# A change to a kernel

A Trainium2 kernel in Tile for eight cores. Each change is traced through the code before it is run; then its result is given, and at the end why.

## The inputs

From the reference program:

~~~python
kernel_name = 'mk_adj_resnorm_d1_adj_r2_f5d0a5'
_drawn_inputs = setup_float32
def setup_float32(seed: int=0):
    np.random.seed(seed)
    _w = jnp.asarray
    def _rec_inputs():
        import jax
        import jax.numpy as jnp
        _gk = jax.random.key(0)
        x = 7.22e-05 + 1 * jax.random.normal(jax.random.fold_in(_gk, 1), (8, 2048, 128), jnp.float32)
        _a = jax.random.bernoulli(jax.random.fold_in(_gk, 2), 0.00195312, (2048, 2048))
        _a = jnp.logical_or(_a, jnp.swapaxes(_a, -1, -2))
        _a = jnp.logical_or(_a, jnp.eye(2048, dtype=bool))
        _af = _a.astype(jnp.float32)
        _af = _af * jax.random.uniform(jax.random.fold_in(_gk, 3), (2048, 2048), jnp.float32, 0.05, 0.119748)
        adj = _af
        return (x, adj)
    x, adj = _rec_inputs()
    def _L0_gnn_setup():
        import jax, jax.numpy as jnp
        import numpy as np
        B, N, F_IN, F_OUT = (8, 2048, 128, 128)
        key = jax.random.key(0)
        k1, k2, k3 = jax.random.split(key, 3)
        H = jax.random.normal(k1, (B, N, F_IN), dtype=jnp.float32)
        W = jax.random.normal(k2, (F_IN, F_OUT), dtype=jnp.float32) * (1.0 / np.sqrt(F_IN))
        A = jax.random.normal(k3, (N, N), dtype=jnp.float32) * (1.414 * np.sqrt(2.0 / (N + N)))
        return {'H': H, 'W': W, 'A': A}
    _L0_gnn_all = _L0_gnn_setup()
    _L0_gnn_in = {k: v for k, v in _L0_gnn_all.items() if k in ('W',)}
    del _L0_gnn_all
    return {'x': x, 'adj': adj, 'L0_gnn_W': _L0_gnn_in['W']}
def setup_float32(seed=0):
    import zlib
    import numpy as np
    out = dict(_drawn_inputs(seed))
    spreads = {}
    factors = {}
    for name, (base, spread) in spreads.items():
        noise = np.random.default_rng([zlib.crc32(name.encode()), seed]).standard_normal(out[name].shape)
        drawn = base * np.exp(spread * noise) if base else spread * noise
        out[name] = jnp.asarray(drawn.astype(out[name].dtype))
    for name, factor in factors.items():
        out[name] = (out[name] * factor).astype(out[name].dtype)
    return out
def setup_inputs():
    return {k: jnp.asarray(v).astype(jnp.bfloat16) for k, v in setup_float32(0).items()}
~~~

## The kernel

This version passes the check below.

~~~python
from concourse import bass, mybir
from concourse.libnrt import (
    CoreAddress,
    get_dma_mask_from_physical,
    logical_to_physical_core_id,
)
from concourse.masks import make_identity
BF = mybir.dt.bfloat16
F32 = mybir.dt.float32
ACT = mybir.ActivationFunctionType
ALU = mybir.AluOpType
AX = mybir.AxisListType
ET = mybir.EngineType
P, K, NB, B, F, J = 128, 16, 256, 8, 128, 2
EPS = 1e-5
FMAX = 3.4028234663852886e38
PARTS = [[(0, 4)], [(4, 8)], [(8, 12), (12, 16)]]
KP = [(c[0][0], c[-1][1]) for c in PARTS]
LAST = len(PARTS) - 1
ON_ACT = [[0, 1], [4, 7], [8, 9, 10, 12, 13]]
def input_shard_spec():
    return {}
def kernel(tc, ins, outs):
    nc = tc.nc
    x, adj, w = ins["x"], ins["adj"], ins["L0_gnn_W"]
    out = outs[0]
    groups = [list(range(8))]
    sync_dep = mybir.DependencyInfo(mybir.DependencyClass.Sync, mybir.DependencyReason.DATA)
    nosync_dep = mybir.DependencyInfo(mybir.DependencyClass.NoSync, mybir.DependencyReason.DATA)
    with (
        tc.sbuf_pool(name="sb", bufs=1) as sb,
        tc.sbuf_pool(name="wk", bufs=3) as wk,
        tc.psum_pool(name="pz", bufs=1) as pz,
        tc.psum_pool(name="po", bufs=4) as po,
    ):
        dall = [sb.tile([P, 8, k1 - k0], F32, name=f"dall{i}") for i, (k0, k1) in enumerate(KP)]
        cuts = [[(1, 8)]] * (B - 1) + [[(1, 4), (4, 8)]]
        recv = [[sb.tile([P, r1 - r0, J * F], BF, name=f"recv{b}_{r0}") for r0, r1 in cuts[b]] for b in range(B)]
        with (
            tc.collective(
                replica_groups=groups,
                shared_outs=[d[:] for d in dall] + [r[:] for rr in recv for r in rr],
                sems=len(KP) + 1 + B,
            ) as cc,
            tc.manual_schedule(engines={ET.PE, ET.SP, ET.DVE, ET.Activation, ET.Pool}),
        ):
            osem = cc.sems[len(KP) :]
            ones = sb.tile([P, NB], BF, name="ones")
            nc.vector.memset(ones[:], 1.0)
            nc.scalar.preload_act_table(ACT.Sqrt)
            def mrows(i):
                return slice(KP[i][0] * P, KP[i][1] * P)
            arow = [[sb.tile([P, (k1 - k0) * P], BF, name=f"arow{i}{j}") for j in range(J)] for i, (k0, k1) in enumerate(KP)]
            acol = [[sb.tile([P, k1 - k0, NB], BF, name=f"acol{k0}") for k0, k1 in ch] for ch in PARTS]
            xown = [sb.tile([P, 4, J * F], BF, name=f"xown{h}") for h in range(2)]
            def load_rows(i, n0):
                lds = [
                    nc.sync.dma_start(out=arow[i][j][:], in_=adj[n0 + j * P : n0 + j * P + P, mrows(i)])
                    for j in range(J)
                ]
                return lds[0]
            def load_cols(i, n0):
                kb, ke = KP[i]
                cols = adj[mrows(i), n0 : n0 + NB].rearrange("(g p k) n -> g p k n", p=P, k=4)
                for g, t in enumerate(acol[i]):
                    yield nc.sync.dma_start(out=t[:], in_=cols[g])
            xt = [[None] * B for _ in PARTS]
            xtile = [[None] * B for _ in PARTS]
            for i, (kb, ke) in enumerate(KP):
                for b in range(B):
                    xtile[i][b] = sb.tile([P, (ke - kb) * F], BF, name=f"x{i}_{b}")
                    xt[i][b] = xtile[i][b][:].rearrange("p (k f) -> p k f", f=F)
            def load_x(i, b):
                kb, ke = KP[i]
                return nc.sync.dma_start(
                    out=xtile[i][b][:].rearrange("p (g c) -> p g c", c=4 * F),
                    in_=x[b, mrows(i), :].rearrange("(g p k) f -> p g (k f)", p=P, k=4),
                )
            wt = sb.tile([P, F], BF, name="wt")
            behind0, behind2 = [], []
            for arm in tc.SwitchCoreId([ET.SP], n=512):
                n0 = (arm.logical % 8) * NB
                load_rows(0, n0)
                list(load_cols(0, n0))
                load_rows(1, n0)
                list(load_cols(1, n0))
                for b in range(3):
                    load_x(0, b)
            for arm in tc.SwitchCoreId([ET.SP], n=512):
                n0 = (arm.logical % 8) * NB
                behind0.append(load_rows(2, n0))
                load_x(0, 3)
                for b, ld in enumerate(load_cols(2, n0)):
                    load_x(0, 4 + b)
            load_x(0, 6)
            load_x(1, 0)
            load_x(1, 1)
            nc.sync.dma_start(out=wt[:], in_=w[:, :])
            load_x(1, 2)
            behind2.append(load_x(1, 3))
            for b in range(4, B - 1):
                load_x(1, b)
            def load_last():
                for arm in tc.SwitchCoreId([ET.SP], n=512):
                    c = arm.logical % 8
                    own = x[:, c * NB : (c + 1) * NB, :].rearrange("b (q e) f -> q b (e f)", e=J)
                    g = c // 2
                    src = dgs[g][:, 0:4] if g < 2 else dgs[2][:, (g - 2) * 4 : (g - 1) * 4]
                    src = src[(c % 2) * 64 : (c % 2) * 64 + 64]
                    for h in range(2):
                        nc.sync.dma_start(out=dn[h::2, :], in_=src[:, 2 * h : 2 * h + 2])
                    load_x(2, 0)
                    nc.sync.dma_start(out=xown[0][:], in_=own[:, 0:4])
                    load_x(2, 1)
                    load_x(2, 2)
                    load_x(2, 3)
                    nc.sync.dma_start(out=xown[1][:], in_=own[:, 4:8])
                load_x(2, 4)
            ident = sb.tile([P, P], BF, name="ident")
            make_identity(nc, ident[:])
            def warm(n):
                t = po.tile([P, 512], F32, name="warm", tag="o")
                for _ in range(n):
                    nc.tensor.matmul(
                        t[:, 0:NB], lhsT=ones[:, 0:P], rhs=ones[:], start=True, stop=True, skip_group_check=True
                    )
            zz = [pz.tile([P, 2, NB], F32, name=f"zz{i}") for i in range(4)]
            S, G = [None] * K, [None] * K
            dpart = [sb.tile([P, k1 - k0], F32, name=f"dpart{i}") for i, (k0, k1) in enumerate(KP)]
            def transposes(i):
                kb, ke = KP[i]
                tp = [po.tile([P, 4, NB], BF, name=f"tp{k0}", tag="o") for k0, _ in PARTS[i]]
                yield tp
                for j in range(J):
                    for t, (k0, k1) in zip(tp, PARTS[i]):
                        for k in range(k0, k1):
                            nc.tensor.transpose(
                                t[:, k - k0, j * P : (j + 1) * P],
                                arow[i][j][:, (k0 - kb) * P + k - k0 : (k1 - kb) * P : 4],
                                ident[:],
                            )
                    yield
            def add_half(t, c, raw, a):
                return nc.vector.tensor_tensor(
                    out=raw[:, a : a + 2], in0=t[:, a : a + 2], in1=c[:, a : a + 2], op=ALU.add
                )
            def relu_sums(i, k0, k1, raw):
                first = last = None
                for k in range(k0, k1):
                    S[k] = stile[k // 4][:, k % 4]
                    acc = dpart[i][:, k - KP[i][0] : k - KP[i][0] + 1]
                    if k in ON_ACT[i]:
                        nc.scalar.activation(out=S[k], in_=raw[:, k % 4], func=ACT.Relu, accum_out=acc)
                    else:
                        last = nc.vector.tensor_scalar(
                            out=S[k], in0=raw[:, k % 4], scalar1=0.0, scalar2=None, op0=ALU.max, op1=ALU.add,
                            accum_out=acc,
                        )
                        first = first or last
                return first, last
            stile = [sb.tile([P, 4, NB], BF, name=f"S{g}") for g in range(K // 4)]
            def new_raw():
                return wk.tile([P, 4, NB], BF, name="raw")
            def exchange(i):
                inc = cc.remote_dma_broadcast_einops(
                    dall[i][:], dpart[i][:], remote_sem=cc.sems[i], repeat="R p f -> S p R f"
                )
                cc.wait_inc(cc.sems[i], inc, acquire=[dall[i][:]])
            dgs = [sb.tile([P, ke - kb], F32, name=f"dg{i}") for i, (kb, ke) in enumerate(KP)]
            drs = [sb.tile([P, ke - kb], F32, name=f"dr{i}") for i, (kb, ke) in enumerate(KP)]
            dn = sb.tile([P, J], F32, name="dn")
            dds = [sb.tile([P, ke - kb], F32, name=f"dd{i}") for i, (kb, ke) in enumerate(KP)]
            def scale_root(i):
                dg = dgs[i]
                nc.vector.tensor_reduce(out=dg[:], in_=dall[i][:].rearrange("p r k -> p k r"), axis=AX.X, op=ALU.add)
                nc.vector.scalar_tensor_tensor(
                    out=dg[:], in0=dg[:], scalar=0.0, in1=dg[:], op0=ALU.is_le, op1=ALU.add
                )
                nc.scalar.sqrt(drs[i][:], dg[:])
            def scale_head(i):
                nc.vector.reciprocal(dds[i][:], drs[i][:])
            def scale_tail(i, ks):
                for k in ks:
                    G[k] = sb.tile([P, NB], BF, name=f"G{k}")
                    dd = dds[i][:, k - KP[i][0] : k - KP[i][0] + 1]
                    if k % 3 == 2:
                        nc.scalar.activation(out=G[k][:], in_=S[k], func=ACT.Copy, scale=dd)
                    else:
                        nc.vector.tensor_scalar(out=G[k][:], in0=S[k], scalar1=dd, scalar2=None, op0=ALU.mult)
            def gemm(i, b, ks=None):
                kb, ke = KP[i]
                z = zz[b % 4][:, b // 4]
                for k in ks or range(kb, ke):
                    nc.tensor.matmul(
                        z, lhsT=xt[i][b][:, k - kb], rhs=G[k][:], start=k == 0 and b < 4, stop=False,
                        skip_group_check=True,
                    )
            def half_gemm(e, k0, k1):
                for i, (kb, ke) in enumerate(KP):
                    for k in range(max(k0, kb), min(k1, ke)):
                        nc.tensor.matmul(
                            zl[e], lhsT=xt[i][B - 1][:, k - kb], rhs=G[k][:, e::2], start=False, stop=False,
                            skip_group_check=True,
                        )
            if True:
                warm(10)
                t0 = transposes(0)
                tp0 = next(t0)
                list(t0)
                warm(6)
                raw = new_raw()
                add_half(tp0[0], acol[0][0], raw, 0)
                add_half(tp0[0], acol[0][0], raw, 2)
                gate, _ = relu_sums(0, 0, 4, raw)
                for ld in behind0:
                    tc.add_manual_dep(ld.ins, gate.ins.name, sync_dep, reason="loads behind the exchange")
                exchange(0)
                t1 = transposes(1)
                tp1 = next(t1)
                list(t1)
                raw = new_raw()
                add_half(tp1[0], acol[1][0], raw, 0)
                add_half(tp1[0], acol[1][0], raw, 2)
                relu_sums(1, 4, 7, raw)
                scale_root(0)
                relu_sums(1, 7, 8, raw)
                scale_head(0)
                scale_tail(0, range(4))
                exchange(1)
                t2 = transposes(2)
                tp2 = next(t2)
                for b in range(3):
                    gemm(0, b)
                next(t2)
                gemm(0, 3)
                next(t2)
                for b in range(4, B - 1):
                    gemm(0, b)
                scale_root(1)
                scale_head(1)
                scale_tail(1, range(4, 8))
                raws = [new_raw() for _ in tp2]
                add_half(tp2[0], acol[2][0], raws[0], 0)
                add_half(tp2[0], acol[2][0], raws[0], 2)
                relu_sums(2, 8, 12, raws[0])
                add_half(tp2[1], acol[2][1], raws[1], 0)
                gate = add_half(tp2[1], acol[2][1], raws[1], 2)
                relu_sums(2, 12, 16, raws[1])
                for ld in behind2:
                    tc.add_manual_dep(ld.ins, gate.ins.name, sync_dep, reason="loads behind the exchange")
                exchange(2)
                for b in range(B - 1):
                    gemm(1, b)
                zl = [None, zz[3][:, 1, 0:P]]
                scale_root(2)
                load_last()
                scale_head(2)
                scale_tail(2, range(8, 16))
                dns = sb.tile([P, J], F32, name="dns")
                nc.scalar.sqrt(dns[:], dn[:])
                epsd = sb.tile([P, J], F32, name="epsd")
                xs = [sb.tile([P, 4, J * F], BF, name=f"xs{h}") for h in range(2)]
                def neg_own(h, b0, b1):
                    for e in range(J):
                        sl = slice(e * F, (e + 1) * F)
                        nc.vector.tensor_scalar(
                            out=xs[h][:, b0:b1, sl], in0=xown[h][:, b0:b1, sl], scalar1=dns[:, e : e + 1], scalar2=-1.0,
                            op0=ALU.mult, op1=ALU.mult,
                        )
                neg_own(0, 0, 1)
                nc.vector.tensor_scalar(out=epsd[:], in0=dn[:], scalar1=EPS, scalar2=None, op0=ALU.mult)
                neg_own(0, 1, 4)
            def ship(done):
                for arm in tc.SwitchCoreId([ET.Pool, ET.SP], n=512):
                    base = arm.logical - arm.logical % 8
                    rank = arm.logical % 8
                    phys0 = logical_to_physical_core_id(base, arm.node_id_4)
                    me = arm.pa.phys % 128
                    mask = get_dma_mask_from_physical(me, phys0)
                    for b, rows in enumerate(done):
                        dst = out[b].rearrange("(r q e) o -> q r (e o)", r=8, e=J)
                        if len(rows) == 1:
                            rows[0].normalise_on_pool()
                            parts, own = [(rows[0].ob[:], slice(0, J * F))], rows[0].ob[:]
                        else:
                            parts = [(r.ob, slice(e * F, (e + 1) * F)) for e, r in enumerate(rows)]
                            own = oblast[:]
                        for h, (r0, r1) in enumerate(cuts[b]):
                            sem = osem[b + h]
                            if r0 <= rank < r1:
                                for o_ap, r_sl in parts:
                                    cc.remote_dma(
                                        recv[b][h][:, rank - r0, r_sl], o_ap, remote_sem=sem,
                                        pid=CoreAddress.from_physical(phys0).pnc, routing_id=arm.pa.rid,
                                        dma_engine_mask=mask,
                                    )
                            if rank == 0:
                                if h == 0:
                                    nc.sync.dma_start(out=dst[:, 0], in_=own)
                                count = 0
                                for r_ in range(r0, r1):
                                    src = logical_to_physical_core_id(base + r_, arm.node_id_4)
                                    count += len(parts) * bin(get_dma_mask_from_physical(src, me)).count("1")
                                cc.wait_inc(sem, count, acquire=[recv[b][h][:]])
                                nc.sync.dma_start(out=dst[:, r0:r1], in_=recv[b][h][:])
            oblast = sb.tile([P, J * F], BF, name="oblast")
            class Rows:
                def __init__(self, b, z, es):
                    self.b, self.es, self.ne = b, es, len(es)
                    self.y = wk.tile([P, NB], BF, name="y")[:, 0 : P * self.ne]
                    nc.scalar.mul(self.y, z, -1.0)
                def scores(self):
                    b, es, ne = self.b, self.es, self.ne
                    o = po.tile([P, 4, F], F32, name="o", tag="o")
                    for i in range(ne):
                        nc.tensor.matmul(
                            o[:, i], lhsT=self.y[:, i::ne], rhs=wt[:], start=True, stop=True, skip_group_check=True
                        )
                    self.u = sb.tile([P, ne, F], F32, name=f"u{b}_{es[0]}")
                    nc.vector.scalar_tensor_tensor(
                        out=self.u[:, 0:ne], in0=o[:, 0:ne], scalar=0.0,
                        in1=xs[b // 4][:, b % 4, es[0] * F : (es[-1] + 1) * F].rearrange("p (e f) -> p e f", f=F),
                        op0=ALU.max, op1=ALU.subtract,
                    )
                def stats(self):
                    self.st = [wk.tile([P, 6], F32, name=f"st{i}") for i in range(self.ne)]
                    for i in range(self.ne):
                        nc.vector.bn_stats(out=self.st[i][:], in_=self.u[:, i])
                def aggregate(self):
                    self.mv = wk.tile([P, J, 2], F32, name="mv")
                    for i in range(self.ne):
                        nc.vector.bn_aggr(out=self.mv[:, i], in_=self.st[i][:])
                    if self.ne == J:
                        self.nm = sb.tile([P, J], F32, name=f"nm{self.b}")
                        nc.vector.tensor_scalar(
                            out=self.nm[:], in0=self.mv[:, :, 0], scalar1=-1.0, scalar2=None, op0=ALU.mult
                        )
                def roots(self):
                    self.sd = wk.tile([P, J], F32, name="sd")
                    for i, e in enumerate(self.es):
                        nc.scalar.activation(
                            out=self.sd[:, i : i + 1], in_=self.mv[:, i, 1:2], func=ACT.Sqrt, bias=epsd[:, e : e + 1]
                        )
                def reciprocals(self):
                    self.rs = sb.tile([P, J], F32, name=f"rs{self.b}_{self.es[0]}")
                    nc.vector.reciprocal(self.rs[:, 0 : self.ne], self.sd[:, 0 : self.ne])
                    if self.ne == J and self.b >= 2:
                        self.nb = sb.tile([P, 1], F32, name=f"nb{self.b}")
                        nc.vector.tensor_tensor(out=self.nb[:], in0=self.nm[:, 0:1], in1=self.rs[:, 0:1], op=ALU.mult)
                def normalise(self):
                    ne, u, mv, rs = self.ne, self.u, self.mv, self.rs
                    if ne == J:
                        ob = self.ob = sb.tile([P, J * F], BF, name=f"ob{self.b}")
                    else:
                        ob = self.ob = oblast[:, self.es[0] * F : (self.es[0] + 1) * F]
                    if ne == J and self.b >= 2:
                        self.done = nc.scalar.activation(
                            out=ob[:, 0:F], in_=u[:, 0], func=ACT.Identity, scale=rs[:, 0:1], bias=self.nb[:]
                        )
                    else:
                        self.done = nc.vector.tensor_scalar(
                            out=ob[:, 0:F], in0=u[:, 0], scalar1=mv[:, 0, 0:1], scalar2=rs[:, 0:1],
                            op0=ALU.subtract, op1=ALU.mult,
                        )
                def normalise_on_pool(self):
                    nc.gpsimd.tensor_scalar(
                        out=self.ob[:, F : 2 * F], in0=self.u[:, 1], scalar1=self.nm[:, 1:2], scalar2=self.rs[:, 1:2],
                        op0=ALU.add, op1=ALU.mult,
                    )
            done_rows = [[] for _ in range(B)]
            late_loads = {1: [(2, 5), (2, 6)], 2: [(0, 7), (1, 7)], 3: [(2, 7)]}
            dones = {}
            def step(prev, b, z, es):
                cur = Rows(b, z, es)
                done_rows[b].append(cur)
                if prev:
                    prev.roots()
                early, done = prev if b == 1 else None, None
                if early:
                    early.reciprocals()
                    early.normalise()
                    done, prev = early.done, None
                cur.scores()
                if prev:
                    prev.reciprocals()
                cur.stats()
                if prev:
                    prev.normalise()
                cur.aggregate()
                if b:
                    dones[b] = done or prev.done
                for n, g in enumerate(late_loads.get(b, [])):
                    ld = load_x(*g)
                    if n == 0:
                        tc.add_manual_dep(ld.ins, dones[b].ins.name, sync_dep, reason="loads behind the sends")
                return cur
            kb, ke = KP[LAST]
            prev = None
            def add_own(b):
                for e in range(J):
                    nc.tensor.matmul(
                        zz[b % 4][:, b // 4, e::2], lhsT=xs[b // 4][:, b % 4, e * F : (e + 1) * F], rhs=ident[:],
                        start=False, stop=e == J - 1, skip_group_check=True,
                    )
            for b in range(B - 1):
                gemm(LAST, b, range(kb, kb + 6))
                if b:
                    prev = step(prev, b - 1, zz[(b - 1) % 4][:, (b - 1) // 4], [0, 1])
                if b == 3:
                    neg_own(1, 0, 4)
                gemm(LAST, b, range(kb + 6, ke))
                add_own(b)
            b = B - 1
            def half_own(e, start, stop):
                nc.tensor.matmul(
                    zl[e], lhsT=xs[b // 4][:, b % 4, e * F : (e + 1) * F], rhs=ident[:], start=start, stop=stop,
                    skip_group_check=True,
                )
            zl[0] = po.tile([P, 512], F32, name="zl0", tag="o")[:, 0:P]
            half_own(0, True, False)
            half_gemm(0, 0, 10)
            r5, r6 = prev, Rows(b - 1, zz[(b - 1) % 4][:, (b - 1) // 4], [0, 1])
            r5.roots()
            r6.scores()
            r5.reciprocals()
            r6.stats()
            r6.aggregate()
            half_gemm(0, 10, K)
            half_gemm(1, 0, 12)
            first = Rows(b, zl[0], [0])
            r5.normalise()
            r6.roots()
            first.scores()
            half_gemm(1, 12, K)
            half_own(1, False, True)
            last = Rows(b, zl[1], [1])
            first.stats()
            r6.reciprocals()
            first.aggregate()
            r6.normalise()
            last.scores()
            first.roots()
            last.stats()
            first.reciprocals()
            last.aggregate()
            first.normalise()
            last.roots()
            last.reciprocals()
            last.normalise()
            done_rows[b - 1].append(r6)
            done_rows[b] += [first, last]
            ship(done_rows)
~~~

## The check

Each version is built for the chip and then run in the instruction-level simulator with its race detector on. The run must end, and the outputs must be finite and agree with the reference within bounds. A version can fail by a data race, a semaphore race, a deadlock, NaN or inf, wrong values, a read of memory that it has not written, or a refusal by the build. The simulator fills memory that was never written with NaN and refuses most reads of bytes that still belong to an earlier tile. Tile gives a tile its slot at its first write; tiles of one tag take their slots in the order in which the code first writes them, while other ready work may be reordered; a deadlock over slots is found when the kernel is built. The race detector takes semaphore waits and drains, with what follows from them, as order. Queue order serves between TensorE's matmuls and transposes, except in the row-tile case below; on another engine it does not order a compute instruction's write after an earlier compute instruction's read, whatever the distance. It also counts as data races, when nothing orders them, two engines on one PSUM bank and 32-partition quadrant, reads included; two matmuls from different row tiles of one tiling mode into one bank and quadrant; and two Pool instructions in which different Q7 cores both read or both write the same 16 partitions, the cores being counted from each operand's start partition. A wait on an engine's compute instruction covers its earlier compute instructions. Most reads of SBUF or PSUM bytes last written under another tensor's name are refused, padding included.

## Change 1, to the kernel above

~~~diff
--- before.py
+++ after.py
@@ -100,6 +100,7 @@
             behind2.append(load_x(1, 3))
             for b in range(4, B - 1):
                 load_x(1, b)
+            load_x(2, 0)
             def load_last():
                 for arm in tc.SwitchCoreId([ET.SP], n=512):
                     c = arm.logical % 8
@@ -107,11 +108,12 @@
                     g = c // 2
                     src = dgs[g][:, 0:4] if g < 2 else dgs[2][:, (g - 2) * 4 : (g - 1) * 4]
                     src = src[(c % 2) * 64 : (c % 2) * 64 + 64]
-                    for h in range(2):
-                        nc.sync.dma_start(out=dn[h::2, :], in_=src[:, 2 * h : 2 * h + 2])
-                    load_x(2, 0)
-                    nc.sync.dma_start(out=xown[0][:], in_=own[:, 0:4])
+                    nc.sync.dma_start(
+                        out=dn[:].rearrange("(p h) e -> p h e", h=2), in_=src.rearrange("p (h e) -> p h e", h=2)
+                    )
+                    nc.sync.dma_start(out=xown[0][:, 0:2], in_=own[:, 0:2])
                     load_x(2, 1)
+                    nc.sync.dma_start(out=xown[0][:, 2:4], in_=own[:, 2:4])
                     load_x(2, 2)
                     load_x(2, 3)
                     nc.sync.dma_start(out=xown[1][:], in_=own[:, 4:8])
@@ -220,13 +222,13 @@
                 list(t1)
                 raw = new_raw()
                 add_half(tp1[0], acol[1][0], raw, 0)
+                scale_root(0)
                 add_half(tp1[0], acol[1][0], raw, 2)
-                relu_sums(1, 4, 7, raw)
-                scale_root(0)
-                relu_sums(1, 7, 8, raw)
                 scale_head(0)
                 scale_tail(0, range(4))
+                relu_sums(1, 4, 8, raw)
                 exchange(1)
+                warm(12)
                 t2 = transposes(2)
                 tp2 = next(t2)
                 for b in range(3):
~~~

### Trace

1. The diff, hunk by hunk.
 - `load_x(2, 0)` leaves the `load_last` arms and joins the SP queue after `load_x(1, 6)`. It writes `xtile[2][0]`.
 - The two `dn[h::2, :]` copies become one DMA, with destination `dn[:].rearrange("(p h) e -> p h e", h=2)` and source `src.rearrange("p (h e) -> p h e", h=2)`.
 - The `xown[0]` load becomes two, `[:, 0:2]` and `[:, 2:4]`, around `load_x(2, 1)`.
 - `scale_root(0)` moves between the two `add_half` calls of part 1. `relu_sums(1, 4, 7)` and `(1, 7, 8)` become one call after `scale_tail(0, ...)`.
 - `warm(12)` is added after `exchange(1)`. It takes one more tile of tag "o" in `po`.

2. The moved load. `xtile[2][0]` is its own tile in `sb` (bufs=1), named `x2_0`, and `load_x(2, 0)` is its only writer. Its reader is `gemm(LAST, 0, ...)`, under the same name. Could it block the SP queue? It follows `load_x(1, 3)`, which waits for `gate = add_half(tp2[1], acol[2][1], raws[1], 2)`. That gate needs `arow[2]` and `acol[2]`, both issued earlier on SP. The load itself waits for no later compute, so no cycle forms.

3. The `xown[0]` split. The two loads cover batches 0:2 and 2:4, together the four batches of the tile. `neg_own(0, 0, 1)` reads batch 0, from the first load, and `neg_own(0, 1, 4)` reads batches 1 to 3, from both. Tile tracks both writes, and every batch read has a writer.

4. The exchange order. `scale_root(0)` reads `dall[0]`, filled under `cc.wait_inc(cc.sems[0], inc, acquire=[dall[0][:]])`. Can a core wait for a peer that waits for it? A peer's send for part 0 needs `dpart[0]`, written by `relu_sums(0, 0, 4, raw)`, which stands before the moved block on every core. `exchange(1)` still follows `relu_sums(1, 4, 8, raw)`. Columns 4 to 7 of S and of `dpart[1]` are all written: 4 and 7 on ScalarE, 5 and 6 on VectorE. Merging the calls drops no k. No circular wait results.

5. Data of the moved arithmetic. `scale_head(0)` still follows the square root, and `scale_tail(0, range(4))` reads S[0..3], written in part 0. The second `add_half` of part 1 still precedes the reads of `raw[:, 2]` and `raw[:, 3]` in `relu_sums`. `raw` has three slots. The first tile is part 0, the second part 1 and the third `raws[0]`, while `raws[1]` reuses part 0's slot, whose readers come earlier. No slot deadlock.

6. PSUM with `warm(12)`. `zz` takes four banks (2*256*4 = 2048 B each) and `po` four, eight in all. First writes under "o" run: warm(10), tp0, warm(6), tp1, warm(12), tp2[0], tp2[1], then the score tiles. If they are taken in rotation, warm(12) gets warm(10)'s bank, tp2[0] gets tp0's after its `add_half` reads, and tp2[1] gets warm(6)'s. The first score tile would then take tp1's, already read by part 1's `add_half`. At the tail `zl0` is followed by three "o" tiles, so four are live at most. The new matmuls use the full 128-row array, on TensorE only, with `start=True`, and `ones` was written by a memset.

7. The `dn` mapping. `dn` is [128, 2] fp32, 8 bytes per partition. The adjacency rows lie as g*512 + 4p + k, so `dn[2p + h, e]` should receive `src[p, 2h + e]`. For core 0, p = 0 this gives dn[0] = src[0, 0:2] and dn[1] = src[0, 2:4]. For p = 31 it gives dn[62] and dn[63], and for p = 63 dn[126] and dn[127]. As index algebra the new pair of views says exactly that. Source columns 2h + e remain within one partition, so the source is legal.

8. The destination as hardware addressing. `dn[:].rearrange("(p h) e -> p h e", h=2)` has dims [step 2 rows, 64], [step 1 row, 2], [step 1, 2]. Dim 1 steps a whole partition and is not the leading dim. The Trainium skill, on DMA engines, says that such an SBUF-side pattern builds and runs but mis-addresses: the partition comes from dim 0 only and later steps run inside that partition's row. The removed `dn[h::2, :]` put the partition stride in dim 0 and was free of this.

9. Does an exemption apply? The rule spares a destination walked through a DGE shape register. Here the shapes are Python constants within each `SwitchCoreId` arm, so the printed lines show none. Could p and h be folded? Steps 2 rows by 64 and 1 row by 2 are mergeable into 1 row by 128, which would be correct. No printed line does this folding, and the source dims do not merge in the same way. It remains a chance only.

10. Followed by hand under the rule: p = 0, h = 0 writes partition 0, bytes 0..7 of `dn`. h = 1 writes partition 0, bytes 8..15, past the 8-byte row. For p = 31, h = 1 lands on partition 62 past the row, and for p = 63 on partition 126. Partitions 1, 3, ..., 127 of `dn` receive nothing, and no other line writes `dn`.

11. The first reader is `nc.scalar.sqrt(dns[:], dn[:])`, over all 128 partitions. Half of them were never written. `epsd` reads them too, and `neg_own` takes `dns` as its scalar. The write past the row is also outside the tensor.

12. Weighing. Loads, exchanges, slots and banks close. The riskiest access is the `dn` destination, whose later dim steps partitions; under the stated rule the failure is the same on every schedule. It should be met first as an access outside `dn` or as the read of unwritten `dn` bytes, ahead of NaN in an output. A refusal by the build is less likely, given that the pattern is said to build. A pass remains possible if the two partition dims are folded into one or the simulator indexes flatly. The forecast is an out-of-bounds or never-written access.

Verdict before the run: it reads memory that it has not written, or goes out of bounds (chance of passing: 38 in 100).

### Result

The version read memory that it had not written, or went out of bounds.

~~~text
concourse.bass_interp.WorkerFailure: Worker process crashed during simulation: 1 (exit code 1), 2 (exit code 1), 3 (exit code 1), 4 (exit code 1)
Worker 1 raised ValueError: dn_8389: access pattern [[4, 64], [1, 4]] at element offset 0, with 4-byte elements, spans bytes [0, 16) of each partition, counted from the tensor's first byte there, but the tensor's bytes there are [0, 8). On trn2 a run past the end does not wrap into the next partition: it lands on whatever is allocated after the tensor in the same one. Keep the access inside the tensor, or allocate one tensor that covers the whole range
(The other workers' errors are in this exception's `raised`, and on stderr.)
~~~

## Trying a fix

Steps 8 and 10 found it. Pattern [[4, 64], [1, 4]] folds h and e into four elements, 16 bytes, against `dn`'s 8. Each parity gets its own DMA with the partition step leading; no other printed destination steps partitions later, so only the merged copy is undone.

~~~diff
--- before.py
+++ after.py
@@ -109,7 +109,6 @@
                     src = dgs[g][:, 0:4] if g < 2 else dgs[2][:, (g - 2) * 4 : (g - 1) * 4]
                     src = src[(c % 2) * 64 : (c % 2) * 64 + 64]
-                    nc.sync.dma_start(
-                        out=dn[:].rearrange("(p h) e -> p h e", h=2), in_=src.rearrange("p (h e) -> p h e", h=2)
-                    )
+                    for h in range(2):
+                        nc.sync.dma_start(out=dn[h::2, :], in_=src[:, 2 * h : 2 * h + 2])
                     nc.sync.dma_start(out=xown[0][:, 0:2], in_=own[:, 0:2])
                     load_x(2, 1)
~~~

`dn[0::2, :]` and `dn[1::2, :]` together cover all 128 partitions, each run being 8 bytes within its row, so `nc.scalar.sqrt(dns[:], dn[:])` finds every value written. The pair adds one DMA per arm, and Tile tracks both. The run stopped before the tail, so a fault there could have been hidden; the split `xown[0]` load, the four "o" slots and the earlier `scale_root(0)` all close by reading, which makes a pass likely. Chance of passing: 90 in 100.

The patched version passed the check.

The pass confirms that two copies with the partition stride in dim 0 cure the fault, and that nothing behind it fails the check; the patched version was not run on a chip. No order is added. Given up is the merging of the two `dn` copies into one DMA. The moved `load_x(2, 0)`, the split `xown[0]` load, the earlier `scale_root(0)` and `warm(12)` passed together; no run tested one alone.

## Why change 1 failed

The deciding rule, stated by the Trainium skill for an SBUF-side DMA, is that the partition comes from dim 0 alone and a run stays in its partition. The message states the second half, and its span of 16 bytes in each partition agrees with the first. Before the change, `dn[h::2, :]` kept these lines safe: its partition stride was dim 0 and each run filled exactly one row of `dn`.

A chip would be harmed too: the skill's DMA page measured on trn2 that such a copy runs and writes whatever follows the tensor in that partition. Here that would be 8 bytes past `dn` on 64 partitions, while the odd rows get no data (not run).

The trace in hindsight. The outcome came by the right cause: steps 8 and 10 decided it, and they hold. Step 9 left open whether p and h would be folded into one dim; the message shows h merged with e instead, and that the simulator does not index flatly.

The count in step 6 holds: the three "o" tiles after `zl0` are the score tiles of `r6`, `first` and `last`.

The patched version keeps the other edits, among them `warm(12)` and the moved `scale_root(0)`, so what steps 2 to 6 concluded about them agrees with its pass.

To carry over. When the SBUF side of a DMA, source or destination, gets a new access pattern, for example through a `rearrange` that splits the partition axis, check that every partition step is in dim 0 and that the later dims stay within the tile's bytes per partition. A destination walked through a DGE shape register may step partitions in later dims.
